# A change to a kernel

A Trainium2 kernel in raw Bass. Each change is traced through the code before it is run; then its result is given, and at the end why.

## The inputs

From the reference program:

~~~python
kernel_name = 'mk_xattn_ffn_d1_seqx_r4_75c39f'
~~~

The reference program's inputs, by name, type and shape:

~~~text
x: float32 [8, 256, 512]
ctx_2048: float32 [8, 256, 512]
L0_xattn_theta_w: float32 [128, 256]
L0_xattn_theta_b: float32 [128]
L0_xattn_phi_w: float32 [128, 256]
L0_xattn_phi_b: float32 [128]
L0_xattn_g_w: float32 [128, 256]
L0_xattn_g_b: float32 [128]
L0_xattn_ln_gamma: float32 [128, 512]
L0_xattn_ln_beta: float32 [128, 512]
L0_xattn_out_w: float32 [256, 128]
L0_xattn_out_b: float32 [256]
L0_ffn_gate_w: float32 [32, 512]
L0_ffn_w_gate: float32 [32, 512, 192]
L0_ffn_w_up: float32 [32, 512, 192]
L0_ffn_w_down: float32 [32, 192, 512]
~~~

## The kernel

This version passes the check below. Parts that the changes do not touch are left out, as marked.

~~~python
from contextlib import ExitStack
import concourse.bass as bass
from concourse import mybir
F32 = mybir.dt.float32
ALU = mybir.AluOpType
ACT = mybir.ActivationFunctionType
AX_X = mybir.AxisListType.X
P = 128
EPS = 1e-5
TOPK = 8
LOWEST = -3.0e38
F32R = mybir.dt.float32r
BF16 = mybir.dt.bfloat16
I32 = mybir.dt.int32
def build(nc, x, ctx2, theta_w, theta_b, phi_w, phi_b, g_w, g_b, gamma, beta, out_w, out_b,
          gate_w, w_gate_up, w_down, out):
    NB, D, T = x.shape
    L = theta_w.shape[0]
    E, HC, _, I = w_gate_up.shape
    H, I = HC * P, I // 2
    U = D // P
    NG = NB * U
# ... lines 23 to 30 stand in the diff
    TOK = NB * D
    REGION = P + TOK
    NT = TOK * TOPK // P + E
    RW = H + E + 1
    LEAST = TOK * TOPK // P
    SLOTS = 8
    G = 32
    LOADS, BLOCKS = HC + 1, 16
    EARLY, ROW_BITS = SLOTS + 2, 17
    assert TOPK == SLOTS and G * HC == P
    NTX = NT + SLOTS
    SPARE = E * REGION
# ... lines 43 to 47 left out
    with ExitStack() as es:
        def sb(name, shape, dt=F32):
            return es.enter_context(nc.sbuf_tensor(name, shape, dt))
        def sem(name):
            return es.enter_context(nc.semaphore(name))
        bank = [es.enter_context(nc.psum_tensor(f"bank{i}", [P, 512], F32)) for i in range(8)]
        THETA, PHI, GPROJ, ATT = 4, 5, 6, 7
# ... lines 55 to 88 left out
        xg = x_all[:, 0:4, :]
        xb = x_all[:, SLOTS:SLOTS + 2, :]
        xw_rows = x_all[:, SLOTS + 2:SLOTS + 4, :].rearrange("p a f -> p (a f)")[:, 0:BLOCKS * (E + 1)]
        xw = xw_rows.rearrange("p (s w) -> p s w", s=BLOCKS)
        sil = probT[:, 0:2, 0:I]
# ... lines 94 to 102 left out
        hR = sb("hR", [P, T])
        owner, tile_in = (hA[0:1, i * NTX:(i + 1) * NTX] for i in range(2))
        row_f, gu_due = (hB[0:1, i * NTX:(i + 1) * NTX] for i in range(2))
# ... lines 106 to 109 left out
        xn2_kept = sb("xn2_kept", [P, U, RW])
# ... lines 111 to 120 left out
        tri_incl = sb("tri_incl", [E, E], BF16)
        ones_b = sb("ones_b", [P, P], BF16)
# ... lines 123 to 129 stand in the diff
        guess12 = sb("guess12", [P, 2 * U])
        term12 = sb("term12", [P, 2 * U])
# ... lines 132 to 146 left out
        pad_rows = sb("pad_rows", [P, RW])
# ... lines 148 to 150 left out
        rowbase_col = sb("rowbase_col", [E, 1])
        row_after = sb("row_after", [E, 1])
        first_row = sb("first_row", [E, 1])
        spare_col = sb("spare_col", [E, 1])
        ones_col = sb("ones_col", [E, 1])
        cum_before = sb("cum_before", [E, 1])
# ... lines 157 to 162 stand in the diff
        n_turns = sb("n_turns", [1, 2], I32)
        n_turns_f = sb("n_turns_f", [1, 1])
        cum_all = sb("cum_all", [1, E])
        cum_col = sb("cum_col", [E, 1])
        past = sb("past", [E, NTX])
        x_row = sb("x_row", [1, NTX], I32)
# ... lines 169 to 173 left out
        first_tile = sb("first_tile", [1, NTX], I32)
# ... lines 175 to 180 left out
        xT_hi = sb("xT_hi", [P, 2, H], F32R)
        xT_lo = sb("xT_lo", [P, 2, H], F32R)
        aA_hi = sb("aA_hi", [P, 2, P], F32R)
# ... lines 184 to 190 stand in the diff
        scores_done rowmax_ready exp_ready erec_ready pn_ready pn_row_ready pt_done pt_copied pv_done
        bnO_done bnO_ready mm1_done mu_ready dmu_ready v_ready mm2_done varh_ready lnh_done guessh_ready halfh_ready termh_ready rstdh_ready hA_ready hB_ready h_ready
        outp_done x2_done bn2_done mv2_ready var2_ready xn2_ready xn2_kept0 xn2_kept1 xnT_done xnT_ready
# ... lines 194 to 200 stand in the diff
        xg_loaded = [sem(f"xg_loaded{i}") for i in range(4)]
        last_scattered = [sem(f"last_scattered{k}") for k in range(TOPK)]
        added = [sem(f"added{i}") for i in range(4)]
        block = es.enter_context(nc.Block())
        def is_last(b):
            return type(b) is int and b == NB - 1
# ... lines 207 to 215 left out
        def wait_apart(eng, passed, *waits):
            for on, value in waits:
                if type(value) is not int or value > 0:
                    eng.wait_ge(on, value)
                    eng.sem_inc(S[passed], 1)
        def run_steps(eng, step):
# ... lines 222 to 226 left out
            step(NB - 2, True, True, True, True, False)
            step(NB - 1, True, True, True, False, False)
            step(NB, True, True, False, False, False)
# ... lines 230 to 236 stand in the diff
                    step(eight, k)
            with eng.Fori(LEAST // SLOTS, NT // SLOTS) as eight:
                with eng.If(2 * eight < turns):
# ... lines 240 to 257 left out
        def is_before(eight, k, first):
            return type(eight) is int and SLOTS * eight + k < first
        def tile_is_before(q, k, first):
            return type(q) is int and 4 * q + k < first
        def load_x_part(eng, rows, i, groups):
            for g in groups:
                eng.dma_start(xg[G * g:G * g + G, i, :].rearrange("t (b f) -> t b f", b=HC),
                              rows[:, g * P:(g + 1) * P].rearrange("(b t) f -> t b f", t=G)).then_inc(xg_loaded[i], 16)
        def load_xw(eng, rows, i, block):
            eng.dma_start(xw[:, bass.ds(block, 1), :].rearrange("p a w -> p (a w)"), rows[:, H:RW]).then_inc(xg_loaded[i], 16)
        def early_row(eng, k, passed, row_reg, code_reg, column_reg, need_reg):
            eng.reg_load(code_reg, early_code[0:1, k:k + 1])
            eng.reg_alu(column_reg, code_reg, ROW_BITS, ALU.logical_shift_right)
            eng.reg_alu(need_reg, column_reg, 1, ALU.max)
            eng.reg_alu(row_reg, code_reg, (1 << ROW_BITS) - 1, ALU.bitwise_and)
            wait_apart(eng, passed, (S["columns_done"], eng.snap(need_reg, min_val=1, max_val=TOPK)))
            return eng.snap(row_reg, min_val=0, max_val=SPARE)
        def load_turns(eng):
            return eng.value_load(n_turns[0:1, 0:1], min_val=LEAST // 4, max_val=NT // 4)
        def load_last_turn(eng):
# ... lines 278 to 283 stand in the diff
            wait_apart(eng, passed, *((added[i], 16 * turns) for i in range(4)))
        def gu_half(w, h):
            return w[:].rearrange("p (s a) k -> p s (a k)", s=2)[:, bass.ds(h, 1), :]
# ... lines 287 to 294 left out
        def load_down_raw(eng, e, s):
            eng.dma_start(down_raw[:, bass.ds(s, 1), :].rearrange("p a (c h) -> p (a c) h", h=H),
                          w_down[bass.ds(e, 1), :, :, :].rearrange("a c p h -> p (a c) h")).then_inc(S["down_raw_loaded"], 16)
        @block.sync
        def _(sp):
            def load_batch(b):
                sp.dma_start(x_all[:, bass.ds(U * b, U), :], x_v[:, bass.ds(U * b, U), :]).then_inc(S["batch_loaded"], 16)
                sp.dma_start(ctx_all[:, bass.ds(U * b, U), :], ctx_v[:, bass.ds(U * b, U), :]).then_inc(S["batch_loaded"], 16)
# ... lines 303 to 308 stand in the diff
            load_gu_raw(sp, 0, 0)
            load_down_raw(sp, 0, 0)
            sp.wait_ge(S["batch_loaded"], 64)
            load_batch(2)
            sp.wait_ge(S["gu_raw_loaded"], 16)
            sp.wait_ge(S["down_raw_loaded"], 16)
            load_gu_raw(sp, 1, 1)
            load_down_raw(sp, 1, 1)
# ... lines 317 to 322 stand in the diff
            with sp.Fori(4, NB) as b:
                sp.wait_ge(S["batch_loaded"], 32 * b)
# ... lines 325 to 330 stand in the diff
                load_gu_raw(sp, e, e % 2)
                sp.wait_ge(S["down_ready"], e - 1)
                sp.wait_ge(S["down_raw_loaded"], 16 * e)
# ... lines 334 to 342 stand in the diff
            sp.wait_ge(S["rows_ready"], 1)
            sp.wait_ge(S["rows_stored"], 16 * (NB + 1))
            for u in range(U):
                sp.wait_ge(S[f"scattered{u}"], 16 * (TOPK * (NB - 1) - LATE[u]))
            row_reg = sp.alloc_register("x_row")
# ... lines 348 to 354 stand in the diff
                return sp.snap(row_reg, min_val=0, max_val=SPARE)
            def load_tile(eight, k):
                i = k % 4
                row = read_row(eight, k)
# ... lines 359 to 376 stand in the diff
            sp.wait_ge(S["tables_ready"], 1)
            turns = load_turns(sp)
            with sp.Fori(1, NT // SLOTS) as eight:
# ... lines 380 to 387 left out
        def _(pool):
# ... lines 389 to 392 left out
            pool.affine_select(out=ident[:], in_=ident[:], compare_op=ALU.not_equal, fill=1.0, base=0,
                               pattern=[[-1, P]], channel_multiplier=1).then_inc(S["const_ready"], 1)
# ... lines 395 to 397 left out
            pool.memset(pad_rows[:], 0.0).then_inc(S["const_zero"], 1)
            pool.iota(token_no[:], [[P, NG]], base=0, channel_multiplier=1).then_inc(S["consts_i"], 1)
            pool.wait_ge(S["const_zero"], 2)
# ... lines 401 to 410 stand in the diff
                               pattern=[[1, E]], channel_multiplier=-1).then_inc(S["consts_f"], 1)
# ... lines 412 to 417 stand in the diff
                pool.indirect_dma_start(out=x_sorted, out_offset=bass.IndirectOffsetOnAxis(ap=to[:, u, k:k + 1], axis=0),
# ... lines 419 to 425 stand in the diff
                if old:
                    scatter(b - 2, 0, 0, TOPK)
                    scatter(b - 2, 1, 0, TOPK)
            with pool.Fori(2, NB - 2) as b:
                step(b, True, True, True, True, True)
# ... lines 431 to 437 stand in the diff
                for u in range(U):
                    if k < LATE[u]:
                        scatter_column(late_rows, late_slots, u, k, last_scattered[k])
                for u in range(U):
                    if k == TOPK - 1:
                        wait_apart(pool, "pool_passed", (S[f"slots_ready{u}"], NB), (S["xn2_ready"], U * (NB - 1) + u + 1))
                    scatter_column(last_rows, last_slots, u, k, last_scattered[k])
            def column_landed(k):
# ... lines 446 to 453 stand in the diff
            def add_tile(sixteen, k):
                j, i, q = BLOCKS * sixteen + k, k % 4, BLOCKS // 4 * sixteen + k // 4
                pool.reg_load(first_reg, first_tile[0:1, bass.ds(j, 1)])
                with pool.If(pool.snap(first_reg, min_val=0, max_val=1) > 0):
                    wait_apart(pool, "pool_passed", *((added[n], 16 * q + 16 * (n < i)) for n in range(4)))
                wait_apart(pool, "pool_passed", (S["y_evac"], j + 1))
                pool.indirect_dma_start(out=out, out_offset=bass.IndirectOffsetOnAxis(ap=xw[:, k, E:E + 1].bitcast(I32), axis=0),
                                        in_=y_sb[:, i, :], in_offset=None, compute_op=ALU.add).then_inc(added[i], 16)
            turns = load_turns(pool)
# ... lines 463 to 477 left out
        def _(act_e):
# ... lines 479 to 586 left out
            run_steps(act_e, step)
# ... lines 588 to 615 stand in the diff
                act_e.alloc_register(n) for n in ("gu_split", "down_split", "gu_raw_next", "down_raw_next"))
# ... lines 617 to 646 left out
            def xT_hi_part(j, s):
                act_e.wait_ge(S["xT_ready"], j + 1)
                act_e.activation(xT_hi[:, s, :], xb[:, s, :], ACT.Copy).then_inc(S["xT_hi_ready"], 1)
            def split_act_hi(j, o):
                act_e.wait_ge(S["actT_done"], j + 1)
                act_e.activation(aA_hi[:, o, :], bank[4 + o][:, 0:P], ACT.Copy)
                act_e.activation(aB[0:I2, o, :], bank[4 + o][0:I2, P:2 * P], ACT.Copy).then_inc(S["aT_hi_ready"], 1)
            def evac_y(j, i, used):
                act_e.wait_ge(S["y_done"], j + 1)
# ... lines 656 to 682 stand in the diff
            evac_y(4 * last + 2, 2, 16 * last)
            evac_y(4 * last + 3, 3, 16 * last)
            act_e.wait_ge(S["gu_raw_loaded"], 16 * E)
            act_e.wait_ge(S["down_raw_loaded"], 16 * E)
        @block.vector
        def _(dve):
            def keep_weights():
                for k in range(3):
                    dve.wait_ge(S["wT_done"], k + 1)
                    dve.tensor_copy(projT[:, k, :, :], bank[k][:, 0:U * L].rearrange("p (u l) -> p u l", u=U)).then_inc(S["wT_ready"], 1)
# ... lines 693 to 699 stand in the diff
                wait_apart(dve, "dve_passed", (S["batch_loaded"], 32 * b + 32))
# ... lines 701 to 709 left out
            def make_slots(b, u):
                rows, to = sorted_rows(b)
# ... lines 712 to 756 left out
            def count_tiles():
# ... lines 758 to 760 left out
                dve.tensor_scalar(n_cmp[:], tile_no[:, 0:TOK // P], float(P), n_col[:], ALU.mult, ALU.is_lt).then_inc(S["n_cmp_ready"], 1)
                dve.tensor_tensor(row_after[:], rowbase_col[:], n_col[:], ALU.add).then_inc(S["n_col_ready"], 1)
# ... lines 763 to 770 stand in the diff
                    keep_weights()
# ... lines 772 to 781 left out
                def add_context():
                    xs = x_all[:, bass.ds(U * b, U), :]
                    dve.tensor_tensor(xs, xs, ctx_all[:, bass.ds(U * b, U), :], ALU.add).then_inc(S["xc_ready"], 1)
                def find_slots():
                    dve.wait_ge(S["mask_ready"], b - 1)
# ... lines 787 to 792 stand in the diff
                    dve.wait_ge(S["key0_ready"], b - 1)
                    dve.scalar_tensor_tensor(key[:], key0[:], 1.0, mask[:], ALU.add, ALU.mult).then_inc(S["key_ready"], 1)
# ... lines 795 to 913 left out
                if prev:
# ... lines 915 to 921 left out
                    dve.tensor_tensor(zl[:], lg, top8[:, :, 0:1].to_broadcast([P, U, E]), ALU.subtract).then_inc(S["zl_ready"], 1)
                    for u in range(U):
                        m = dve.match_replace(repl[:, u, :], top8[:, u, :], lg[:, u, :], LOWEST)
                    m.then_inc(S["repl_ready"], 1)
# ... lines 926 to 933 stand in the diff
            dve.tensor_scalar(past[:], tile_no[:], cum_col[:], None, ALU.is_ge).then_inc(S["past_ready"], 1)
# ... lines 935 to 943 stand in the diff
            dve.tensor_reduce(n_turns_f[:], turn_cmp, AX_X, ALU.add).then_inc(S["turns_ready"], 1)
            dve.wait_ge(S["turns_ready"], 1)
# ... lines 946 to 957 stand in the diff
            dve.wait_ge(S["need_ready"], 1)
# ... lines 959 to 964 stand in the diff
            dve.tensor_scalar(down_due, tile_in, 4.0, None, ALU.is_ge).then_inc(S["due_found"], 1)
            dve.scalar_tensor_tensor(raw_due, tile_in, 2.0, owner, ALU.is_ge, ALU.add).then_inc(S["due_found"], 1)
            dve.wait_ge(S["due_found"], 5)
            dve.scalar_tensor_tensor(first_tile[:], owner, float(E), is_first, ALU.is_ge, ALU.max)
            dve.scalar_tensor_tensor(gu_due, owner, 2.0, gu_due, ALU.mult, ALU.add).then_inc(S["due_found"], 1)
            dve.scalar_tensor_tensor(down_due, tile_in, 1.0, down_due, ALU.is_ge, ALU.add).then_inc(S["due_found"], 1)
            dve.scalar_tensor_tensor(in_range, owner, float(E - 3), in_range, ALU.is_le, ALU.mult).then_inc(S["due_found"], 1)
            dve.tensor_scalar(raw_due, raw_due, 2.0, float(E), ALU.add, ALU.min).then_inc(S["due_found"], 1)
            dve.wait_ge(S["due_found"], 9)
            dve.tensor_scalar(gu_due, gu_due, 1.0, float(2 * E), ALU.add, ALU.min).then_inc(S["due_found"], 1)
            dve.tensor_tensor(down_due, down_due, owner, ALU.add).then_inc(S["due_found"], 1)
            dve.tensor_tensor(is_first, is_first, in_range, ALU.mult).then_inc(S["due_found"], 1)
            dve.wait_ge(S["due_found"], 12)
            dve.tensor_scalar(down_due, down_due, float(E), None, ALU.min).then_inc(S["due_found"], 1)
            dve.scalar_tensor_tensor(raw_due, raw_due, 2.0, is_first, ALU.mult, ALU.add).then_inc(S["due_found"], 1)
            dve.wait_ge(S["due_found"], 14)
            dve.scalar_tensor_tensor(gu_due, gu_due, 64.0, down_due, ALU.mult, ALU.add).then_inc(S["due_found"], 1)
# ... lines 982 to 999 stand in the diff
                done = dve.snap(gu_done_reg, min_val=4, max_val=2 * E)
                with dve.If(done < gu_due):
# ... lines 1002 to 1008 left out
            def split_down_lo(down_due):
                done = dve.snap(down_done_reg, min_val=2, max_val=E)
                with dve.If(done < down_due):
                    wait_apart(dve, "dve_passed", (S["down_hi_ready"], done + 1))
                    h = dve.snap(done & 1, min_val=0, max_val=1)
# ... lines 1014 to 1047 stand in the diff
        def _(pe):
# ... lines 1049 to 1055 stand in the diff
                    m = pe.transpose(bank[k][:, u * L:(u + 1) * L], raw_proj[:, k, u * P:(u + 1) * P], ident[:])
                m.then_inc(S["wT_done"], 1)
            pe.wait_ge(S["outw_loaded"], 16)
# ... lines 1059 to 1066 left out
            def keep_clock(n):
                for _ in range(n):
                    pe.matmul(bank[GPROJ][:, T // 2:T], gu_hi[:, 0, 0:P], gu_hi[:, 0, 0:T // 2], start=True, stop=True)
            def fill(n):
# ... lines 1071 to 1204 left out
                        m.then_inc(S["logits_done"], 1)
            run_steps(pe, step)
# ... lines 1207 to 1221 stand in the diff
            gu_need_reg = pe.alloc_register("gu_needed")
            def transpose_act(j, o):
                pe.wait_ge(S["act_ready"], j + 1)
                pe.transpose(bank[4 + o][:, 0:P], act[:, o, 0:P], ident[:])
                pe.transpose(bank[4 + o][0:I2, P:2 * P], act[:, o, P:I], ident[:]).then_inc(S["actT_done"], 1)
# ... lines 1227 to 1242 left out
            def read_next_expert(j, i):
                pe.reg_load(found_reg, experts_next[0:1, bass.ds(j, 1)])
                pe.reg_alu(experts_reg[i], found_reg, 1, ALU.max)
                pe.reg_alu(half_reg[i], experts_reg[i], 1, ALU.add)
                pe.reg_alu(half_reg[i], half_reg[i], 1, ALU.bitwise_and)
            def ffn(eight, k):
                j = SLOTS * eight + k
                s, o, i = k % 2, 1 - k % 2, k % 4
                pe.reg_alu(gu_need_reg, experts_reg[i], 2, ALU.mult)
                h = pe.snap(half_reg[i], min_val=0, max_val=1)
                begun = j + 1 if type(j) is int else pe.snap(j + 1)
                pe.wait_ge(S["gu_ready"], pe.snap(gu_need_reg, min_val=2, max_val=2 * E))
                pe.wait_ge(S["xT_hi_ready"], begun)
                out_gu = bank[2 + s][:, 0:2 * I]
                def gate_up(w, c):
                    return gu_half(w, h)[:, :, c * 2 * I:(c + 1) * 2 * I].rearrange("p a i -> p (a i)")
# ... lines 1259 to 1265 stand in the diff
                for c in range(HC):
                    m = pe.matmul(out_gu, xT_lo[:, s, c * P:(c + 1) * P], gate_up(gu_hi, c), start=False, stop=(c == HC - 1))
# ... lines 1268 to 1275 stand in the diff
            transpose_act(4 * last + 3, 1)
            down(4 * last + 2, 2, False)
# ... lines 1278 to 1282 left out
def kernel(**inputs):
# ... lines 1284 to 1291 left out
    last = down[:, P:, :]
# ... lines 1293 to 1308 left out
~~~

## The check

Each version is built for the chip and then run in the instruction-level simulator with its race detector on. The run must end, and the outputs must be finite and agree with the reference within bounds. A version can fail by a data race, a semaphore race, a deadlock, NaN or inf, wrong values, a read of memory that it has not written, or a refusal by the build. The simulator fills memory that was never written with NaN and refuses most reads of bytes that still belong to an earlier tile.

## Change 1, to the kernel above

~~~diff
--- before.py
+++ after.py
@@ -23,8 +23,9 @@
     TC = T // P
     I2 = I - P
     VARH_AFTER = 2
-    WARM, WARM_OUT = 20, 10
-    SHARED = 3
+    WARM, WARM_OUT, WARM_FIRST = 20, 10, 12
+    SHARED = 2, 3
+    FIXED = 2
     FILL, FILL_LAST = (3, 2), (2, 4)
     LATE = 6, 6
     assert L == P and H == T
@@ -123,7 +124,7 @@
         zero_b = sb("zero_b", [P, T], BF16)
         rowbase_i = sb("rowbase_i", [P, E], I32)
         rowbase = sb("rowbase", [P, E])
-        tile_no_i = sb("tile_no_i", [E, NTX], I32)
+        tile_no_i = hR[0:E, 0:NTX].bitcast(I32)
         tile_no = sb("tile_no", [E, NTX])
         var12 = sb("var12", [P, 2 * U])
         ln12 = sb("ln12", [P, 2 * U])
@@ -157,6 +158,8 @@
         owned = sb("owned", [E, NTX])
         n_col = sb("n_col", [E, 1])
         n_cmp = sb("n_cmp", [E, TOK // P])
+        least_tiles = sb("least_tiles", [E, 1])
+        fixed_need = sb("fixed_need", [1, 1], I32)
         n_tile0 = sb("n_tile0", [E, 1])
         n_tile = sb("n_tile", [E, 1])
         n_tile_b = sb("n_tile_b", [E, 1], BF16)
@@ -184,7 +187,7 @@
         aA_lo = sb("aA_lo", [P, 2, P], F32R)
         aB = sb("aB", [P, 2, P], F32R)
         x_sorted = nc.dram_tensor("x_sorted", [SPARE + P, RW], F32, kind="Internal").ap()
-        names = """batch_loaded proj_loaded outw_loaded gatew_loaded vec_loaded gu_raw_loaded down_raw_loaded pad_zeroed rows_stored
+        names = """batch_loaded proj_loaded outw_loaded gatew_loaded vec_loaded gu_raw_loaded down_raw_loaded pad_zeroed first_region_padded rows_stored
         const_zero const_ready consts_i consts_f wT_done wT_ready
         bn1_done mv1_ready var1_ready ln_done guess_ready half_ready term_ready rstd_ready xn1_ready xc_ready
         theta_done theta_ready phi_done phi_ready g_done gx_ready
@@ -194,7 +197,7 @@
         logits_done top8_ready zl_ready ez_ready repl_ready mask_ready ez_top_ready wsum_ready wrec_ready
         pos_done key0_ready key_ready key8_ready mask0_added mask_sum_ready slots_ready0 slots_ready1 scattered0 scattered1 columns_done
         count_done n_col_ready n_cmp_ready n_tile0_ready n_tile_ready cum_done cum_ready past_ready owner_done owner_ready
-        turn_cmp_ready turns_ready first_row_ready row_done row_f_ready rows_ready need_ready early_ready due_found tables_ready
+        fixed_rows turn_cmp_ready turns_ready first_row_ready row_done row_f_ready rows_ready need_ready early_ready due_found tables_ready
         gu_hi_ready gu_ready down_hi_ready down_ready xT_ready xT_hi_ready xT_lo_ready gu_done sil_ready act_ready
         actT_done aT_hi_ready aT_lo_ready y_done y_evac dve_passed pool_passed act_passed sp_passed""".split()
         S = {n: sem(n) for n in names}
@@ -230,7 +233,7 @@
             step(NB + 1, True, False, False, False, False)
         def run_tiles(eng, step):
             turns = load_turns(eng)
-            for k in range(SLOTS):
+            for k in range(FIXED, SLOTS):
                 step(0, k)
             with eng.Fori(1, LEAST // SLOTS) as eight:
                 for k in range(SLOTS):
@@ -278,6 +281,8 @@
             return eng.value_load(n_turns[0:1, 1:2], min_val=LEAST // 4 - 1, max_val=NT // 4 - 1)
         def column_count(k):
             return 16 * (U + sum(k < late for late in LATE))
+        def fixed_rows(k):
+            return x_sorted[P + k * P:P + k * P + P, :]
         def wait_added(eng, passed):
             eng.wait_ge(S["tables_ready"], 1)
             turns = load_turns(eng)
@@ -303,6 +308,11 @@
             def store_rows(b):
                 wait_apart(sp, "sp_passed", (S["x2_done"], U * b + U))
                 sp.dma_start(out_v[:, bass.ds(U * b, U), :], x_all[:, bass.ds(U * b, U), :]).then_inc(S["rows_stored"], 16)
+            def pad_first_region(b):
+                if type(b) is not int or b > 0:
+                    sp.wait_ge(S["first_region_padded"], 16 * b)
+                sp.dma_start(x_sorted[bass.ds(P + U * P * b, U * P), :].rearrange("(u p) h -> p u h", p=P),
+                             pad_rows[:].rearrange("p (a h) -> p a h", a=1).to_broadcast([P, U, RW])).then_inc(S["first_region_padded"], 16)
             load_batch(0)
             sp.wait_ge(S["batch_loaded"], 32)
             load_batch(1)
@@ -317,6 +327,7 @@
             sp.wait_ge(S["batch_loaded"], 96)
             load_batch(3)
             sp.wait_ge(S["const_ready"], 7)
+            pad_first_region(0)
             sp.dma_start(x_sorted[0:SPARE, :].rearrange("(e r) h -> r e h", e=E)[0:P],
                          pad_rows[:].rearrange("p (a h) -> p a h", a=1).to_broadcast([P, E, RW])).then_inc(S["pad_zeroed"], 16)
             sp.dma_start(x_sorted[SPARE:SPARE + P, :], pad_rows[:]).then_inc(S["pad_zeroed"], 16)
@@ -325,6 +336,7 @@
                 sp.wait_ge(S["mv1_ready"], b)
                 load_batch(b)
                 store_rows(b - 4)
+                pad_first_region(b - 3)
             def load_early(e):
                 sp.wait_ge(S["gu_ready"], 2 * (e - 1))
                 sp.wait_ge(S["gu_raw_loaded"], 16 * e)
@@ -334,9 +346,22 @@
                 load_down_raw(sp, e, e % 2)
             with sp.Fori(NB - 4, NB - 2) as b:
                 store_rows(b)
+                pad_first_region(b + 1)
             load_early(2)
-            with sp.Fori(NB - 2, NB) as b:
-                store_rows(b)
+            store_rows(NB - 2)
+            pad_first_region(NB - 1)
+            need_fixed = sp.alloc_register("need_fixed")
+            for u in range(U):
+                sp.wait_ge(S[f"scattered{u}"], 16 * TOPK * (NB - 3))
+            sp.wait_ge(S["rows_stored"], 16 * (NB - 1))
+            sp.wait_ge(S["xn2_ready"], U * (NB - 2))
+            sp.wait_ge(S["fixed_rows"], 1)
+            sp.reg_load(need_fixed, fixed_need[0:1, 0:1])
+            sp.wait_ge(S["fixed_rows"], sp.snap(need_fixed, min_val=1, max_val=2))
+            for k in range(FIXED):
+                load_x_part(sp, fixed_rows(k), k, range(HC))
+                load_xw(sp, fixed_rows(k), k, k)
+            store_rows(NB - 1)
             load_early(3)
             sp.dma_start(out[TOK:TOK + P, :], zero_rows).then_inc(S["rows_stored"], 16)
             sp.wait_ge(S["pad_zeroed"], 32)
@@ -348,7 +373,7 @@
             code_reg = sp.alloc_register("early_code")
             column_reg, need_reg = (sp.alloc_register(n) for n in ("column", "columns_needed"))
             def read_row(eight, k):
-                if is_before(eight, k, 1) or not is_before(eight, k, EARLY):
+                if not is_before(eight, k, EARLY):
                     sp.reg_load(row_reg, x_row[0:1, bass.ds(SLOTS * eight + k, 1)])
                 else:
                     return early_row(sp, k, "sp_passed", row_reg, code_reg, column_reg, need_reg)
@@ -359,18 +384,16 @@
                 if not is_before(eight, k, 4):
                     sp.wait_ge(S["xT_ready"], SLOTS * eight + k - 3)
                 rows = x_sorted[bass.ds(row, P), :]
-                if is_before(eight, k, SHARED):
+                if type(eight) is int and SLOTS * eight + k in SHARED:
                     load_x_part(sp, rows, i, range(HC // 2))
-                    if k:
-                        load_xw(sp, rows, i, k)
+                    load_xw(sp, rows, i, k)
                     return
                 load_x_part(sp, rows, i, range(HC))
                 block = k % BLOCKS if type(eight) is int else SLOTS * sp.snap((eight + k // SLOTS) & 1, min_val=0, max_val=1) + k % SLOTS
                 load_xw(sp, rows, i, block)
             sp.wait_ge(last_scattered[TOPK - 1], column_count(TOPK - 1))
-            load_tile(0, 0)
             sp.wait_ge(S["early_ready"], 1)
-            for k in range(1, EARLY):
+            for k in range(FIXED, EARLY):
                 load_tile(0, k)
             for k in range(TOPK):
                 sp.wait_ge(last_scattered[k], column_count(k))
@@ -401,10 +424,10 @@
             pool.iota(pad_rows[:, RW - 1:RW].bitcast(I32), [[0, 1]], base=TOK, channel_multiplier=1).then_inc(S["const_ready"], 1)
             pool.iota(rowbase_i[:], [[REGION, E]], base=P, channel_multiplier=0).then_inc(S["consts_i"], 1)
             pool.iota(tile_no_i[:], [[1, NTX]], base=0, channel_multiplier=0).then_inc(S["consts_i"], 1)
-            pool.memset(ones_col[:], 1.0)
+            pool.memset(ones_col[:], 1.0).then_inc(S["consts_i"], 1)
             pool.iota(rowbase_col_i, [[0, 1]], base=P, channel_multiplier=REGION).then_inc(S["consts_i"], 1)
             pool.wait_ge(S["const_ready"], 7)
-            pool.wait_ge(S["consts_i"], 4)
+            pool.wait_ge(S["consts_i"], 5)
             pool.affine_select(out=tri[:], in_=ones_b[:], compare_op=ALU.is_gt, fill=0.0, base=0,
                                pattern=[[1, P]], channel_multiplier=-1).then_inc(S["consts_f"], 1)
             pool.affine_select(out=tri_incl[:], in_=ones_b[0:E, 0:E], compare_op=ALU.is_ge, fill=0.0, base=0,
@@ -412,6 +435,8 @@
             pool.tensor_copy(rowbase[:], rowbase_i[:]).then_inc(S["consts_f"], 1)
             pool.tensor_copy(tile_no[:], tile_no_i[:]).then_inc(S["consts_f"], 1)
             pool.tensor_copy(rowbase_col[:], rowbase_col_i).then_inc(S["consts_f"], 1)
+            pool.affine_select(out=least_tiles[:], in_=ones_col[:], compare_op=ALU.not_equal, fill=float(FIXED), base=0,
+                               pattern=[[0, 1]], channel_multiplier=1).then_inc(S["consts_f"], 1)
             pool.affine_select(out=spare_col[:], in_=zero_col, compare_op=ALU.not_equal, fill=float(SPARE), base=1 - E,
                                pattern=[[0, 1]], channel_multiplier=1).then_inc(S["consts_f"], 1)
             def scatter_column(rows, to, u, k, done):
@@ -419,7 +444,7 @@
                                         in_=rows[:, u, :], in_offset=None).then_inc(done, 16)
             def scatter(b, u, lo, hi):
                 if lo == 0:
-                    wait_apart(pool, "pool_passed", (S[f"slots_ready{u}"], b + 1), (S[f"xn2_kept{u}"], b + 1))
+                    wait_apart(pool, "pool_passed", (S["first_region_padded"], 16 * b + 16), (S[f"slots_ready{u}"], b + 1), (S[f"xn2_kept{u}"], b + 1))
                 for k in range(lo, hi):
                     scatter_column(xn2_kept, slots, u, k, S[f"scattered{u}"])
             def step(b, old, prev, cur, nxt, nxt2):
@@ -431,7 +456,7 @@
             step(NB - 2, True, True, True, True, False)
             step(NB - 1, True, True, True, False, False)
             for u in range(U):
-                wait_apart(pool, "pool_passed", (S[f"slots_ready{u}"], NB - 1), (S["xn2_ready"], U * (NB - 2) + u + 1))
+                wait_apart(pool, "pool_passed", (S["first_region_padded"], 16 * NB), (S[f"slots_ready{u}"], NB - 1), (S["xn2_ready"], U * (NB - 2) + u + 1))
                 for k in reversed(range(LATE[u], TOPK)):
                     scatter_column(late_rows, late_slots, u, k, S[f"scattered{u}"])
             def scatter_last(k):
@@ -446,8 +471,13 @@
                 wait_apart(pool, "columns_done", (last_scattered[k], column_count(k)))
             for k in reversed(range(1, TOPK)):
                 scatter_last(k)
+                if k == TOPK - 3:
+                    for u in range(U):
+                        pool.wait_ge(S[f"scattered{u}"], 16 * (TOPK * (NB - 1) - LATE[u]))
                 if k < TOPK - 2:
                     column_landed(k + 2)
+                if k == TOPK - 3:
+                    pool.sem_inc(S["fixed_rows"], 1)
             pool.wait_ge(S["tables_ready"], 1)
             pool.wait_ge(S["rows_stored"], 16 * (NB + 1))
             first_reg = pool.alloc_register("first")
@@ -588,28 +618,8 @@
             act_e.activation(act_table[:, 1:2], eps[:], ACT.Silu)
             code_reg, row_reg, column_reg, need_reg = (act_e.alloc_register(n) for n in ("early_code", "x_row", "column", "columns_needed"))
             def load_shared(k):
-                if k == 0:
-                    act_e.reg_load(row_reg, x_row[0:1, 0:1])
-                    row = act_e.snap(row_reg, min_val=0, max_val=SPARE)
-                else:
-                    row = early_row(act_e, k, "act_passed", row_reg, code_reg, column_reg, need_reg)
-                rows = x_sorted[bass.ds(row, P), :]
-                load_x_part(act_e, rows, k, range(HC // 2, HC))
-                if k == 0:
-                    load_xw(act_e, rows, k, k)
-            act_e.wait_ge(S["turns_ready"], 3)
-            turns = load_turns(act_e)
-            last = load_last_turn(act_e)
-            act_e.wait_ge(S["pad_zeroed"], 32)
-            act_e.wait_ge(S["rows_ready"], 1)
-            for u in range(U):
-                act_e.wait_ge(S[f"scattered{u}"], 16 * (TOPK * (NB - 1) - LATE[u]))
-            act_e.wait_ge(last_scattered[TOPK - 1], column_count(TOPK - 1))
-            act_e.wait_ge(S["rows_stored"], 16 * (NB + 1))
-            load_shared(0)
-            act_e.wait_ge(S["early_ready"], 1)
-            for k in range(1, SHARED):
-                load_shared(k)
+                row = early_row(act_e, k, "act_passed", row_reg, code_reg, column_reg, need_reg)
+                load_x_part(act_e, x_sorted[bass.ds(row, P), :], k, range(HC // 2, HC))
             due_reg, gu_due_reg, down_due_reg, gu_raw_due_reg, down_raw_due_reg = (
                 act_e.alloc_register(n) for n in ("due", "gu_due", "down_due", "gu_raw_due", "down_raw_due"))
             gu_done_reg, down_done_reg, gu_raw_reg, down_raw_reg = (
@@ -656,27 +666,45 @@
                 if used is not None:
                     act_e.wait_ge(added[i], used)
                 act_e.activation(y_sb[:, i, :], bank[6 + i % 2][:], ACT.Copy).then_inc(S["y_evac"], 1)
+            def gate(j, s):
+                act_e.wait_ge(S["gu_done"], j + 1)
+                act_e.activation(sil[:, s, :], bank[2 + s][:, 0:I], ACT.Silu).then_inc(S["sil_ready"], 1)
             def ffn(q, k):
                 j = 4 * q + k
                 s, o = k % 2, 1 - k % 2
+                if tile_is_before(q, k, FIXED):
+                    return
                 read_due(j)
-                act_e.wait_ge(S["gu_done"], j + 1)
-                act_e.activation(sil[:, s, :], bank[2 + s][:, 0:I], ACT.Silu).then_inc(S["sil_ready"], 1)
+                gate(j, s)
                 xT_hi_part(j + 2, s)
-                if not tile_is_before(q, k, 1):
-                    split_act_hi(j - 1, o)
+                split_act_hi(j - 1, o)
                 split_gu_hi(read_bits(act_e, gu_due_reg, due_reg, 13, 0, 2 * E))
                 split_down_hi(read_bits(act_e, down_due_reg, due_reg, 7, 63, E), j)
                 load_coming_gu(read_bits(act_e, gu_raw_due_reg, due_reg, 0, 1, 1))
                 load_coming_down(read_bits(act_e, down_raw_due_reg, due_reg, 1, 63, E))
-                if not tile_is_before(q, k, 2):
-                    evac_y(j - 2, (k - 2) % 4, None if tile_is_before(q, k, 6) else 16 * (q + (k - 6) // 4 + 1))
+                evac_y(j - 2, (k - 2) % 4, None if tile_is_before(q, k, 6) else 16 * (q + (k - 6) // 4 + 1))
             act_e.reg_mov(gu_done_reg, 4)
             act_e.reg_mov(down_done_reg, 2)
             act_e.reg_mov(gu_raw_reg, 4)
             act_e.reg_mov(down_raw_reg, 4)
-            for k in range(2):
+            for k in range(FIXED):
                 xT_hi_part(k, k)
+            gate(0, 0)
+            act_e.wait_ge(S["turns_ready"], 3)
+            turns = load_turns(act_e)
+            last = load_last_turn(act_e)
+            act_e.wait_ge(S["pad_zeroed"], 32)
+            for u in range(U):
+                act_e.wait_ge(S[f"scattered{u}"], 16 * (TOPK * (NB - 1) - LATE[u]))
+            act_e.wait_ge(last_scattered[TOPK - 1], column_count(TOPK - 1))
+            act_e.wait_ge(S["rows_stored"], 16 * (NB + 1))
+            act_e.wait_ge(S["early_ready"], 1)
+            for k in SHARED:
+                load_shared(k)
+            split_act_hi(0, 0)
+            gate(1, 1)
+            xT_hi_part(2, 0)
+            xT_hi_part(3, 1)
             act_e.wait_ge(S["tables_ready"], 1)
             run_quarters(act_e, turns, ffn)
             split_act_hi(4 * last + 3, 1)
@@ -693,7 +721,7 @@
                 dve.wait_ge(S["wT_done"], 5)
                 dve.tensor_copy(outT[:], bank[3][:, 0:D]).then_inc(S["wT_ready"], 1)
                 dve.tensor_copy(gateT[:], bank[4][:, 0:HC * E].rearrange("p (c e) -> p c e", c=HC)).then_inc(S["wT_ready"], 1)
-                dve.wait_ge(S["consts_f"], 6)
+                dve.wait_ge(S["consts_f"], 7)
             def rows_of(tensor, g):
                 return tensor[:, bass.ds(g, 1), :].rearrange("p a t -> p (a t)")
             def row_stats(b):
@@ -763,8 +791,8 @@
                 dve.wait_ge(S["n_cmp_ready"], 1)
                 dve.tensor_reduce(n_tile0[:], n_cmp[:], AX_X, ALU.add).then_inc(S["n_tile0_ready"], 1)
                 dve.wait_ge(S["n_tile0_ready"], 1)
-                dve.tensor_scalar(n_tile_b[:], n_tile0[:], 1.0, None, ALU.max).then_inc(S["n_tile_ready"], 1)
-                dve.tensor_scalar(n_tile[:], n_tile0[:], 1.0, None, ALU.max).then_inc(S["n_tile_ready"], 1)
+                dve.tensor_scalar(n_tile_b[:], n_tile0[:], least_tiles[:], None, ALU.max).then_inc(S["n_tile_ready"], 1)
+                dve.tensor_scalar(n_tile[:], n_tile0[:], least_tiles[:], None, ALU.max).then_inc(S["n_tile_ready"], 1)
             def step(b, old, prev, cur, nxt, nxt2):
                 if nxt and not cur:
                     row_stats(b + 1)
@@ -787,6 +815,8 @@
                     dve.wait_ge(S["ez_ready"], b - 1)
                     dve.tensor_tensor(ez_top[:], ez[:], mask[:], ALU.mult).then_inc(S["ez_top_ready"], 1)
                     dve.wait_ge(S["pos_done"], b - 1)
+                    if is_last(b):
+                        dve.tensor_scalar(fixed_need[:], bank[THETA][0:1, 2 * U * E:2 * U * E + 1], float(FIXED * P), 1.0, ALU.is_lt, ALU.add).then_inc(S["fixed_rows"], 1)
                     dve.tensor_tensor(key0[:], bank[THETA][:, 2 * U * E:3 * U * E].rearrange("p (u e) -> p u e", u=U),
                                       rowbase[:].rearrange("p (a e) -> p a e", a=1).to_broadcast([P, U, E]), ALU.add).then_inc(S["key0_ready"], 1)
                     dve.tensor_tensor(mask_sum[:], mask_sum[:], mask[:, 0, :], ALU.add).then_inc(S["mask0_added"], 1)
@@ -926,8 +956,28 @@
                     dve.wait_ge(S["repl_ready"], b)
                     dve.tensor_tensor(mask[:], repl[:], lg, ALU.is_lt).then_inc(S["mask_ready"], 1)
             run_steps(dve, step)
+            def block_of(q, i):
+                return 4 * (q % 4) + i if type(q) is int else 4 * dve.snap(q & 3, min_val=0, max_val=3) + i
+            def transpose_x(q, k):
+                n, i = divmod(k, 4)
+                if not tile_is_before(q, k, 2):
+                    dve.wait_ge(S["xT_lo_ready"], 4 * q + k - 1)
+                dve.wait_ge(xg_loaded[i], 16 * LOADS * (q + n + 1))
+                dve.transpose(xb[:, i % 2, :].rearrange("p (c b t) -> p b c t", c=HC, b=HC),
+                              xg[:, i, :]).then_inc(S["xT_ready"], 1)
+            def xT_lo_part(j, s):
+                dve.wait_ge(S["xT_hi_ready"], j + 1)
+                dve.tensor_tensor(xT_lo[:, s, :], xb[:, s, :], xT_hi[:, s, :].bitcast(F32), ALU.subtract).then_inc(S["xT_lo_ready"], 1)
+            def split_act_lo(j, o):
+                dve.wait_ge(S["aT_hi_ready"], j + 1)
+                dve.tensor_tensor(aA_lo[:, o, :], bank[4 + o][:, 0:P], aA_hi[:, o, :].bitcast(F32), ALU.subtract)
+                dve.tensor_tensor(aB[I2:2 * I2, o, :], bank[4 + o][0:I2, P:2 * P], aB[0:I2, o, :].bitcast(F32), ALU.subtract).then_inc(S["aT_lo_ready"], 1)
+            def gate_product(j, s, gates):
+                dve.wait_ge(S["sil_ready"], j + 1)
+                dve.scalar_tensor_tensor(act[:, s, :], sil[:, s, :], gates, bank[2 + s][:, I:2 * I], ALU.mult, ALU.mult).then_inc(S["act_ready"], 1)
+            transpose_x(0, 0)
             dve.wait_ge(S["cum_done"], 1)
-            dve.tensor_copy(cum_col[:], bank[2][0:E, 0:1]).then_inc(S["cum_ready"], 1)
+            dve.tensor_copy(cum_col[:], bank[0][0:E, 0:1]).then_inc(S["cum_ready"], 1)
             dve.wait_ge(S["cum_ready"], 1)
             dve.wait_ge(S["n_tile_ready"], 2)
             dve.tensor_tensor(cum_before[:], cum_col[:], n_tile[:], ALU.subtract).then_inc(S["cum_ready"], 1)
@@ -935,9 +985,13 @@
             dve.wait_ge(S["n_col_ready"], 2)
             dve.scalar_tensor_tensor(first_row[:], cum_col[:], float(-P), row_after[:], ALU.mult, ALU.add).then_inc(S["first_row_ready"], 1)
             dve.wait_ge(S["cum_ready"], 2)
+            dve.wait_ge(S["first_row_ready"], 1)
+            dve.tensor_copy(first_row[0:1, :], rowbase_col[0:1, :]).then_inc(S["first_row_ready"], 1)
             dve.wait_ge(S["past_ready"], 1)
             dve.scalar_tensor_tensor(owned[:], tile_no[:], cum_before[:], past[:], ALU.is_ge, ALU.subtract).then_inc(S["past_ready"], 1)
-            dve.tensor_copy(cum_all[:], bank[3][0:1, 0:E]).then_inc(S["cum_ready"], 1)
+            dve.tensor_copy(cum_all[:], bank[1][0:1, 0:E]).then_inc(S["cum_ready"], 1)
+            xT_lo_part(0, 0)
+            transpose_x(0, 1)
             dve.wait_ge(S["cum_ready"], 3)
             dve.tensor_scalar(turn_cmp, tile_no[0:1, 0:NT // 4 + 1], 4.0, cum_all[:, E - 1:E], ALU.mult, ALU.is_lt).then_inc(S["turn_cmp_ready"], 1)
             dve.wait_ge(S["turn_cmp_ready"], 1)
@@ -946,12 +1000,12 @@
             dve.tensor_copy(n_turns[:, 0:1], n_turns_f[:]).then_inc(S["turns_ready"], 1)
             dve.tensor_scalar(n_turns[:, 1:2], n_turns_f[:], -1.0, None, ALU.add).then_inc(S["turns_ready"], 1)
             dve.wait_ge(S["row_done"], 1)
-            dve.scalar_tensor_tensor(row_f, tile_no[0:1, :], float(P), bank[7][0:1, 0:NTX], ALU.mult, ALU.add).then_inc(S["row_f_ready"], 1)
+            dve.scalar_tensor_tensor(row_f, tile_no[0:1, :], float(P), bank[0][0:1, 0:NTX], ALU.mult, ALU.add).then_inc(S["row_f_ready"], 1)
             dve.wait_ge(S["row_f_ready"], 1)
             dve.tensor_scalar(x_row[:], row_f, float(SPARE), None, ALU.min).then_inc(S["rows_ready"], 1)
             dve.wait_ge(S["owner_done"], 1)
-            dve.tensor_copy(owner, bank[4][0:1, 0:NTX]).then_inc(S["owner_ready"], 1)
-            dve.tensor_tensor(tile_in, tile_no[0:1, :], bank[5][0:1, 0:NTX], ALU.subtract).then_inc(S["owner_ready"], 1)
+            dve.tensor_copy(owner, bank[1][0:1, 0:NTX]).then_inc(S["owner_ready"], 1)
+            dve.tensor_tensor(tile_in, tile_no[0:1, :], bank[1][0:1, NTX:2 * NTX], ALU.subtract).then_inc(S["owner_ready"], 1)
             dve.wait_ge(S["owner_ready"], 2)
             dve.tensor_scalar(column_need, owner[:, 0:EARLY], float(TOPK - 1), 1.0, ALU.min, ALU.add).then_inc(S["need_ready"], 1)
             dve.tensor_scalar(expert_of[:], owner, float(E - 1), None, ALU.min).then_inc(S["owner_ready"], 1)
@@ -959,6 +1013,7 @@
             dve.scalar_tensor_tensor(early_code[:], column_need, float(1 << ROW_BITS), row_f[:, 0:EARLY], ALU.mult, ALU.add).then_inc(S["early_ready"], 1)
             dve.wait_ge(S["owner_ready"], 3)
             dve.tensor_scalar(experts_next[:, 0:NTX - 1], owner[:, 1:NTX], float(E - 1), 1.0, ALU.min, ALU.add).then_inc(S["rows_ready"], 1)
+            xT_lo_part(1, 1)
             dve.tensor_scalar(is_first, tile_in, 0.0, None, ALU.is_equal).then_inc(S["due_found"], 1)
             dve.tensor_scalar(in_range, owner, 2.0, None, ALU.is_ge).then_inc(S["due_found"], 1)
             dve.tensor_scalar(gu_due, tile_in, 3.0, 1.0, ALU.min, ALU.max).then_inc(S["due_found"], 1)
@@ -982,18 +1037,6 @@
             dve.wait_ge(S["due_found"], 15)
             dve.scalar_tensor_tensor(dve_due[:], gu_due, 32.0, expert_of[:], ALU.mult, ALU.add)
             dve.scalar_tensor_tensor(act_due[:, 0:NTX - 1], gu_due[:, 1:NTX], 128.0, raw_due[:, 0:NTX - 1], ALU.mult, ALU.add).then_inc(S["tables_ready"], 1)
-            def block_of(q, i):
-                return 4 * (q % 4) + i if type(q) is int else 4 * dve.snap(q & 3, min_val=0, max_val=3) + i
-            def transpose_x(q, k):
-                n, i = divmod(k, 4)
-                if not tile_is_before(q, k, 2):
-                    dve.wait_ge(S["xT_lo_ready"], 4 * q + k - 1)
-                dve.wait_ge(xg_loaded[i], 16 * LOADS * (q + n + 1))
-                dve.transpose(xb[:, i % 2, :].rearrange("p (c b t) -> p b c t", c=HC, b=HC),
-                              xg[:, i, :]).then_inc(S["xT_ready"], 1)
-            def xT_lo_part(j, s):
-                dve.wait_ge(S["xT_hi_ready"], j + 1)
-                dve.tensor_tensor(xT_lo[:, s, :], xb[:, s, :], xT_hi[:, s, :].bitcast(F32), ALU.subtract).then_inc(S["xT_lo_ready"], 1)
             due_reg, expert_reg, gu_due_reg, down_due_reg, gu_done_reg, down_done_reg = (
                 dve.alloc_register(n) for n in ("due", "expert", "gu_due", "down_due", "gu_split", "down_split"))
             def split_gu_lo(gu_due, level=0):
@@ -1014,34 +1057,31 @@
                     dve.tensor_tensor(down_lo[:, bass.ds(h, 1), :], down_raw[:, bass.ds(h, 1), :],
                                       down_hi[:, bass.ds(h, 1), :].bitcast(F32), ALU.subtract).then_inc(S["down_ready"], 1)
                     dve.reg_alu(down_done_reg, down_done_reg, 1, ALU.add)
-            def split_act_lo(j, o):
-                dve.wait_ge(S["aT_hi_ready"], j + 1)
-                dve.tensor_tensor(aA_lo[:, o, :], bank[4 + o][:, 0:P], aA_hi[:, o, :].bitcast(F32), ALU.subtract)
-                dve.tensor_tensor(aB[I2:2 * I2, o, :], bank[4 + o][0:I2, P:2 * P], aB[0:I2, o, :].bitcast(F32), ALU.subtract).then_inc(S["aT_lo_ready"], 1)
             def ffn(q, k):
                 j = 4 * q + k
                 s, o = k % 2, 1 - k % 2
+                if tile_is_before(q, k, FIXED):
+                    return
                 transpose_x(q, k + 2)
                 dve.reg_load(due_reg, dve_due[0:1, bass.ds(j, 1)])
                 e = read_bits(dve, expert_reg, due_reg, 0, E - 1, E - 1)
                 split_gu_lo(read_bits(dve, gu_due_reg, due_reg, 11, 0, 2 * E))
                 split_down_lo(read_bits(dve, down_due_reg, due_reg, 5, 63, E))
-                dve.wait_ge(S["sil_ready"], j + 1)
-                dve.scalar_tensor_tensor(act[:, s, :], sil[:, s, :], xw_rows[:, bass.ds((E + 1) * block_of(q, k) + e, 1)], bank[2 + s][:, I:2 * I],
-                                         ALU.mult, ALU.mult).then_inc(S["act_ready"], 1)
+                gate_product(j, s, xw_rows[:, bass.ds((E + 1) * block_of(q, k) + e, 1)])
                 xT_lo_part(j + 2, s)
-                if not tile_is_before(q, k, 1):
-                    split_act_lo(j - 1, o)
+                split_act_lo(j - 1, o)
             dve.wait_ge(S["tables_ready"], 1)
             dve.wait_ge(S["turns_ready"], 3)
             turns = load_turns(dve)
             last = load_last_turn(dve)
             dve.reg_mov(gu_done_reg, 4)
             dve.reg_mov(down_done_reg, 2)
-            transpose_x(0, 0)
-            xT_lo_part(0, 0)
-            transpose_x(0, 1)
-            xT_lo_part(1, 1)
+            gate_product(0, 0, xw[:, 0, 0:1])
+            split_act_lo(0, 0)
+            gate_product(1, 1, xw[:, 1, 0:1])
+            for k in range(2, 4):
+                transpose_x(0, k)
+                xT_lo_part(k, k % 2)
             run_quarters(dve, turns, ffn)
             split_act_lo(4 * last + 3, 1)
         @block.tensor
@@ -1049,7 +1089,7 @@
             pe.wait_ge(S["const_ready"], 7)
             for _ in range(12):
                 pe.matmul(bank[7][:, 0:P], ident[:], mean_mat[:], start=True, stop=True)
-            pe.wait_ge(S["consts_f"], 6)
+            pe.wait_ge(S["consts_f"], 7)
             pe.wait_ge(S["proj_loaded"], 48)
             for k in range(3):
                 for u in range(U):
@@ -1207,15 +1247,8 @@
             pe.wait_ge(S["mask_sum_ready"], NB)
             pe.matmul(bank[1][0:E, 0:1], mask_sum[:], ones_b[:, 0:1], start=True, stop=True).then_inc(S["count_done"], 1)
             pe.wait_ge(S["n_tile_ready"], 1)
-            pe.matmul(bank[2][0:E, 0:1], tri_incl[:], n_tile_b[:], start=True, stop=True)
-            pe.matmul(bank[3][0:1, 0:E], n_tile_b[:], tri_incl[:], start=True, stop=True).then_inc(S["cum_done"], 1)
-            pe.wait_ge(S["past_ready"], 2)
-            pe.wait_ge(S["first_row_ready"], 1)
-            pe.matmul(bank[7][0:1, 0:NTX], first_row[:], owned[:], start=True, stop=False)
-            pe.matmul(bank[7][0:1, 0:NTX], spare_col[:], past[:], start=False, stop=True).then_inc(S["row_done"], 1)
-            pe.wait_ge(S["key0_ready"], NB)
-            pe.matmul(bank[4][0:1, 0:NTX], ones_col[:], past[:], start=True, stop=True)
-            pe.matmul(bank[5][0:1, 0:NTX], n_tile[:], past[:], start=True, stop=True).then_inc(S["owner_done"], 1)
+            pe.matmul(bank[0][0:E, 0:1], tri_incl[:], n_tile_b[:], start=True, stop=True)
+            pe.matmul(bank[1][0:1, 0:E], n_tile_b[:], tri_incl[:], start=True, stop=True).then_inc(S["cum_done"], 1)
             half_reg = [pe.alloc_register(f"half{i}") for i in range(4)]
             experts_reg = [pe.alloc_register(f"experts{i}") for i in range(4)]
             found_reg = pe.alloc_register("experts_found")
@@ -1259,7 +1292,10 @@
                 for c in range(HC):
                     pe.matmul(out_gu, xT_hi[:, s, c * P:(c + 1) * P], gate_up(gu_hi, c), start=(c == 0), stop=False)
                     pe.matmul(out_gu, xT_hi[:, s, c * P:(c + 1) * P], gate_up(gu_lo, c), start=False, stop=False)
-                read_next_expert(j, (k + 1) % 4)
+                if not is_before(eight, k, FIXED - 1):
+                    if is_before(eight, k, FIXED):
+                        pe.wait_ge(S["rows_ready"], 2)
+                    read_next_expert(j, (k + 1) % 4)
                 if not is_before(eight, k, 1):
                     transpose_act(j - 1, o)
                 pe.wait_ge(S["xT_lo_ready"], begun)
@@ -1268,8 +1304,20 @@
                 m.then_inc(S["gu_done"], 1)
                 if not is_before(eight, k, 2):
                     down(j - 2, (k - 2) % 4, is_before(eight, k, 4))
-            for to, value in ((experts_reg[0], 1), (half_reg[0], 0)):
-                pe.reg_mov(to, value)
+            for k in range(FIXED):
+                pe.reg_mov(experts_reg[k], 1)
+                pe.reg_mov(half_reg[k], 0)
+            pe.wait_ge(S["cum_ready"], 1)
+            ffn(0, 0)
+            pe.wait_ge(S["past_ready"], 2)
+            pe.wait_ge(S["first_row_ready"], 2)
+            pe.matmul(bank[0][0:1, 0:NTX], first_row[:], owned[:], start=True, stop=False)
+            pe.matmul(bank[0][0:1, 0:NTX], spare_col[:], past[:], start=False, stop=True).then_inc(S["row_done"], 1)
+            pe.wait_ge(S["cum_ready"], 3)
+            pe.matmul(bank[1][0:1, 0:NTX], ones_col[:], past[:], start=True, stop=True)
+            pe.matmul(bank[1][0:1, NTX:2 * NTX], n_tile[:], past[:], start=True, stop=True).then_inc(S["owner_done"], 1)
+            ffn(0, 1)
+            keep_clock(WARM_FIRST)
             pe.wait_ge(S["turns_ready"], 3)
             last = load_last_turn(pe)
             run_tiles(pe, ffn)
~~~

### Trace

1. Hunks in order.
 - Constants: WARM_FIRST, SHARED = 2, 3, and FIXED = 2.
 - `tile_no_i` becomes a view of `hR`.
 - New `least_tiles` and `fixed_need`; semaphores `first_region_padded` and `fixed_rows`.
 - `run_tiles` begins at FIXED.
 - SP: `pad_first_region`, an early load of tiles 0 and 1, and a later `store_rows(NB-1)`.
 - Pool: `consts_i` 5, `consts_f` 7, waits on the pads, and an increment of `fixed_rows`.
 - ACT: the load of shared tiles moves; tiles 0 and 1 are done by hand.
 - DVE: `fixed_need`, the `first_row` override, tile work among the tables, and banks 0 and 1 in place of 2, 3, 4, 5, 7.
 - PE: `ffn(0,0)` and `ffn(0,1)` are called around the table matmuls, and the `key0_ready` wait is removed.

2. Constant counts. `consts_i` gets token_no, rowbase_i, tile_no_i, ones_col and rowbase_col_i: 5, matching the wait. `consts_f` gets tri, tri_incl, rowbase, tile_no, rowbase_col, least_tiles and spare_col: 7, matching both 7-waits. The affine_select value is p, so partition 0 gets 2.0 and the others keep 1.0. `ones_col` is written before it is read, because the wait for 5 includes its memset.

3. Can `hR` be overwritten before Pool copies `tile_no_i`? PE waits for `consts_f` 7 before its first weight transpose, and `keep_weights` does too. The writers of `hR` are left out; its place beside hA and hB suggests values derived from PE output, which would come after.

4. Tile layout. Other experts end at `row_after`, so their short tile reaches back into padding. Expert 0 now has `first_row[0] = rowbase_col[0]` = P, so tile t starts at P + P*t and its short tile runs forward. Those rows need padding: pad b writes rows P+256b to P+256b+255 (U=2), for b = 0..NB-1, which covers TOK rows. Issues: 0; then b-3 for b=4..NB-1 gives 1..NB-4; then NB-3, NB-2; then NB-1. That is NB increments of 16, each behind a wait for the former.

5. Can a pad erase a scattered row? Through batch b, expert 0 has at most 256(b+1) rows, all inside pads 0..b. `scatter` waits for 16b+16, and the late scatter for 16*NB. The last batch follows on the same Pool stream. Pads that are still to come write higher rows only.

6. Does that wait form a cycle? Pad b, for b = 1..NB-4, sits in SP's trip b+3, behind `mv1_ready` b+3 and `x2_done` of batch b-1, and pads NB-3 and NB-2 in the second loop behind `x2_done` of batch b-1; Pool needs pad b in step b+2, later than these. Pad NB-1 sits behind `load_early(2)`, whose `gu_ready` 2 comes from left-out split lines. Nothing printed makes it depend on the late scatter.

7. Do the fixed loads read complete rows? Key order puts expert 0, the smallest row number, in column 7. `fixed_need` is taken at b=NB-1 after `pos_done` NB-2, so it is for batch NB-3. `tri` is strict, so partition 0 holds the count over batches 0..NB-4. If it is at least 256, need is 1 and `scattered` at 16*TOPK*(NB-3) covers those batches. Otherwise need is 2: Pool increments after `scattered` has reached 16*(TOPK*(NB-1)-6) and column 7 has landed. Late columns 6 and 7 are counted in `scattered`, so expert 0 is complete.

8. The Trainium skill's DMA page warns that DMAs in flight on one semaphore can meet each other's count. Could batch NB-3 fill the count for NB-4? `slots` and `xn2_kept` are single buffers; rewriting them requires the earlier scatters to have ended, in the left-out lines of `make_slots`. The 16*TOPK*(NB-3) boundary is then exact. The later total is the full total.

9. Can the `fixed_rows` wait for 1 be met by Pool's increment first? Pool's follows `slots_ready` NB, which DVE produces after its `fixed_need` instruction. The order is DVE, then Pool. The register is loaded after the first increment, so its bytes are written.

10. SBUF destinations. Tiles 0 and 1 go to x_all 0:2, and gates to x_all 10:12 (batch 5). SP waits for `rows_stored` 16*(NB-1), the full count so far, and `xn2_ready` U*(NB-2). Two NTX rows fit in hA, so NTX is at most 256, which with 16 tiles per batch bounds NB; batch 5 must lie within batches 0..NB-3, plausible for NB = 8. Load counts: tiles 0 and 1 get 4+1 = 5 increments of 16; tiles 2 and 3 get SP 2+1 and ACT 2 = 5. `LOADS` is 5. The first 256 rows are pad 0, which SP waited for before pad 1.

11. PSUM. `cum` goes to banks 0 and 1 after `n_tile_ready`, which follows the read of the count in bank 1. The last reader of bank 0 is in left-out lines, but the last batch's router work precedes `mask_sum_ready` NB. The row matmul into bank 0 waits for `past_ready` 2, after the `cum_col` read. The owner matmul waits for `cum_ready` 3, after the `cum_all` read. The two owner matmuls share bank 1 in disjoint columns and neither accumulates, so the cleared bits do no harm; 2*NTX is at most 512.

12. What replaces `key0_ready` NB for bank 4? The first write there is `transpose_act(0,0)` inside `ffn(0,1)`. It follows `cum_ready` waits, which DVE gives after its steps. Bank 2 is first written after `cum_ready` 1 and `xT_hi_ready` 1, past both readers' steps. `sil` lies in probT, and `gate(0,0)` waits for `gu_done` 1, after PE's last read of probT.

13. Cycle check on the start. DVE transposes tile 0, copies cum, and waits for ACT's hi part 0. PE's `ffn(0,0)` gets hi and lo 1. Row and owner matmuls are issued before `ffn(0,1)`, so DVE can finish `rows_ready` 2. In `ffn(0,1)`, `transpose_act(0,0)` waits for `act_ready` 1. DVE reaches `gate_product(0,0)` after its tables, which need only the matmuls already issued and hi part 1. ACT has done gate 0; its `split_act_hi(0,0)` waits for `actT_done` 1, then gate 1 for `gu_done` 2. DVE's `split_act_lo(0,0)` follows it, and product 1 follows gate 1. The chain moves.

14. Buffers at tiles 2 and 3. hi part 2 overwrites slot 0 after `gu_done` 2; hi part 3 likewise slot 1. `transpose_x(0,2)` waits for lo 1 and `transpose_x(0,3)` for lo 2. `ffn(0,2)` writes bank 2 after `act_ready` 1 was passed in `ffn(0,1)`.

15. Are table duties of tiles 0 and 1 lost? `gu_due` is 2*owner + clip(tile_in,1,3) + 1: tiles 0 and 1 give 2, tile 2 gives 3 or 4, and 4 are already done. The down due is at most 1 against 2 done. `is_first` for raw gate loads needs owner at least 2, and raw down is not beyond 2 experts. Nothing is due. PE's expert registers 0 and 1 hold 1 with half 0; `read_next_expert(1, 2)` follows `rows_ready` 2.

16. `keep_clock` reads gu_hi half 0 after `gu_done` 2. ACT splits weights only in `ffn` from tile 2, after `gu_done` 3, which a later PE matmul gives. `keep_clock` writes bank 6 before that bank's first `down` matmul. Safe.

17. Tile bound: expert 0 may add one, but at least eight experts have tokens and each loses a fraction to rounding, so the sum stays at most M+E = NT.

18. Forecast: pass. The riskiest new access is the early read of tiles 0 and 1 from x_sorted beside running scatters, closed by the wait on `fixed_rows` for `need_fixed`. Residual risk lies in left-out readers of bank 0 and users of `hR`.

Verdict before the run: it passes the check (chance of passing: 79 in 100).

### Result

The version was refused by the build.

~~~text
loaded_wait: it waits on a semaphore against a value that is loaded from memory and that nothing bounds; a chip waits for ever on a negative one: load it with value_load(min_val=, max_val=), which asserts them, or wait against max(value, 0): ['SP_SP_need_fixed_snap_188']
~~~

## Trying a fix

The build refuses a wait on SP whose value is `need_fixed`, here `need_fixed_snap_188`. Change 1 fills that register with `sp.reg_load(need_fixed, fixed_need[0:1, 0:1])` and waits for `fixed_rows` at `sp.snap(need_fixed, min_val=1, max_val=2)`. DVE computes only 1 or 2, but the bounds given to `snap` are a declaration: no instruction keeps a loaded word from being negative. The snapped wait is the line that set the refusal off. Step 9 checked that the word is written, not that it is bounded. A repair needs an enforced lower bound between load and wait. `early_row` has one, `ALU.max` with 1 into a second register before its wait, and PE's `experts_reg` has one too. The same form fits here and leaves 1 and 2 unchanged; no other printed wait lacks a bound.

~~~diff
--- before.py
+++ after.py
@@ -351,5 +351,5 @@
             store_rows(NB - 2)
             pad_first_region(NB - 1)
-            need_fixed = sp.alloc_register("need_fixed")
+            fixed_found, need_fixed = (sp.alloc_register(n) for n in ("fixed_found", "need_fixed"))
             for u in range(U):
                 sp.wait_ge(S[f"scattered{u}"], 16 * TOPK * (NB - 3))
@@ -357,5 +357,6 @@
             sp.wait_ge(S["xn2_ready"], U * (NB - 2))
             sp.wait_ge(S["fixed_rows"], 1)
-            sp.reg_load(need_fixed, fixed_need[0:1, 0:1])
+            sp.reg_load(fixed_found, fixed_need[0:1, 0:1])
+            sp.reg_alu(need_fixed, fixed_found, 1, ALU.max)
             sp.wait_ge(S["fixed_rows"], sp.snap(need_fixed, min_val=1, max_val=2))
             for k in range(FIXED):
~~~

The wait now takes a value that `ALU.max` keeps at 1 or more, in the form that `early_row` already uses on SP, so the refusal should go. The maximum changes neither 1 nor 2, so the order of loads and scatters stays as traced. The patch adds one SP register, a small risk. The larger risk is that the refusal hid a race around the early loads, the shared banks or `hR`, since nothing has been simulated yet. Chance of passing: 77 in 100.

The patched version passed the check.

The run confirms that the clamp answers the refusal and that no second fault showed in the check; the patched version was not run on a chip. The patch cures the fault: `ALU.max` gives the wait a bound that an instruction enforces. It leaves the 1 or 2 that DVE writes unchanged, so the wait is for the same count as before; what is new is the enforced bound. It adds no wait and takes back no part of the change; it costs one more register and one more register instruction on SP.

## Why change 1 failed

The rule comes from the message: a wait's value that is loaded from memory must be bounded by `value_load(min_val=, max_val=)` or by a maximum, and bounds given to `snap` do not count. The value itself is sound, but the check does not follow it through memory. Before the change these lines were protected because the fixed load did not exist: tile 0 was loaded after waits against constant counts, and `early_row` clamped its own.

On a chip. The build refuses this version, so no program exists and nothing reaches a chip.

On a chip. The build refuses this version, so no program exists and nothing reaches a chip.

The trace in hindsight. Step 9 handled the very wait and closed it with "The register is loaded after the first increment, so its bytes are written." It asked who writes the value and never whether a wait may take a register loaded from memory with nothing but `snap` bounds. Step 7 likewise used the value 1 or 2 as settled, which it is, but the build asks for more. Both steps hold in what they state about the value; what is false is the forecast of a pass in step 18, which was made without that question.

The printed code showed a pattern. `early_row` runs `eng.reg_alu(need_reg, column_reg, 1, ALU.max)` before its wait, although column codes are already built as at least 1. `read_next_expert` clamps with `pe.reg_alu(experts_reg[i], found_reg, 1, ALU.max)` before `ffn` waits on it, and `load_turns` uses `value_load`. A clamp with no arithmetic purpose points to a builder's rule, and the new wait lacked it.

To carry over. When a change adds a semaphore wait against a register loaded from memory, check that the value passes through `ALU.max` with 0 or more, or a bounded `value_load`, as the kernel's other printed waits of this kind do; bounds on `snap` alone did not satisfy this build.
